# Attention chunk stage: the transposed softmax weights and maxima go through an SBUF copy before the Vector and Scalar engines use them

A Trainium2 kernel in raw Bass, reviewed for correctness before it was run.

## The reference

~~~python
import numpy as np
import jax
import jax.numpy as jnp
def _softmax(x, axis=-1):
    return jax.nn.softmax(x, axis=axis)
def _gelu(x):
    return jax.nn.gelu(x, approximate=True)
def _silu(x):
    return jax.nn.silu(x)
def _sigmoid(x):
    return jax.nn.sigmoid(x)
def _layernorm(x, axis=-1, eps=1e-05):
    m = jnp.mean(x, axis=axis, keepdims=True)
    v = jnp.var(x, axis=axis, keepdims=True)
    return (x - m) / jnp.sqrt(v + eps)
def _scatter_add(tgt, idx, src, axis=0):
    return tgt.at[idx].add(src)
def _segment_sum(src, seg, n):
    return jax.ops.segment_sum(src, seg, n)
kernel_name = 'mk_gnn_preln_d4_gnn_r8_3beef2'
def setup_inputs(seed: int=0):
    np.random.seed(seed)
    _w = jnp.asarray
    def _rec_inputs():
        import jax
        import jax.numpy as jnp
        _gk = jax.random.key(seed)
        x = -0.0005121 + 1.001 * jax.random.normal(jax.random.fold_in(_gk, 1), (6250, 64), jnp.float32)
        src = jax.random.randint(jax.random.fold_in(_gk, 2), (200000,), 0, 6250, jnp.int32)
        dst = jax.random.randint(jax.random.fold_in(_gk, 3), (200000,), 0, 6250, jnp.int32)
        _o = jnp.argsort(dst, stable=True)
        src = src[_o]
        dst = dst[_o]
        edge_attr_16 = 0.000254156 + 0.999948 * jax.random.normal(jax.random.fold_in(_gk, 11), (200000, 16), jnp.float32)
        edge_attr_64 = -6.74381e-05 + 0.999835 * jax.random.normal(jax.random.fold_in(_gk, 12), (200000, 64), jnp.float32)
        return (x, src, dst, edge_attr_16, edge_attr_64)
    x, src, dst, edge_attr_16, edge_attr_64 = _rec_inputs()
    def _L0_gnn_setup():
        import jax, jax.numpy as jnp
        import numpy as np
        N, E = (6250, 100000)
        NODE_DIM, EDGE_DIM, HEADS = (64, 16, 4)
        C = NODE_DIM // HEADS
        NEG_SLOPE = 0.2
        BN_EPS = 1e-05
        key = jax.random.key(seed)
        ks = jax.random.split(key, 12)
        glorot = lambda k, shape: jax.random.normal(k, shape, jnp.float32) * np.sqrt(2.0 / (shape[0] + shape[-1]))
        return {'x': jax.random.normal(ks[0], (N, NODE_DIM), jnp.float32), 'edge_index': jax.random.randint(ks[1], (2, E), 0, N, jnp.int32), 'edge_attr': jax.random.normal(ks[2], (E, EDGE_DIM), jnp.float32), 'W_l': glorot(ks[3], (NODE_DIM, HEADS * C)), 'b_l': jnp.zeros((HEADS * C,), jnp.float32), 'W_r': glorot(ks[4], (NODE_DIM, HEADS * C)), 'b_r': jnp.zeros((HEADS * C,), jnp.float32), 'W_e': glorot(ks[5], (EDGE_DIM, HEADS * C)), 'att': glorot(ks[6], (HEADS, C)), 'bias': jnp.zeros((HEADS * C,), jnp.float32), 'gamma': jnp.ones((NODE_DIM,), jnp.float32), 'beta': jnp.zeros((NODE_DIM,), jnp.float32)}
    _L0_gnn_all = _L0_gnn_setup()
    _L0_gnn_in = {k: v for k, v in _L0_gnn_all.items() if k in ('W_l', 'b_l', 'W_r', 'b_r', 'W_e', 'att', 'bias', 'gamma', 'beta')}
    del _L0_gnn_all
    def _L1_gnn_setup():
        import jax, jax.numpy as jnp
        import numpy as np
        N_NODES = 12500
        N_EDGES = 200000
        IN_DIM = 64
        OUT_DIM = 64
        T_STEPS = 4
        W_SCALE = 0.01
        key = jax.random.key(seed)
        k0, k1, k2, k3, k4, k5 = jax.random.split(key, 6)
        Xv = jax.random.normal(k0, (N_NODES, IN_DIM), dtype=jnp.float32)
        edge_index = jax.random.randint(k1, (2, N_EDGES), 0, N_NODES, dtype=jnp.int64)
        W1 = jax.random.normal(k2, (OUT_DIM, IN_DIM), dtype=jnp.float32) * W_SCALE
        W2 = jax.random.normal(k3, (OUT_DIM, OUT_DIM), dtype=jnp.float32) * W_SCALE
        W3 = jax.random.normal(k4, (OUT_DIM, OUT_DIM), dtype=jnp.float32) * W_SCALE
        W4 = jax.random.normal(k5, (OUT_DIM, 1), dtype=jnp.float32) * W_SCALE
        return {'Xv': Xv, 'edge_index': edge_index, 'W1': W1, 'W2': W2, 'W3': W3, 'W4': W4}
    _L1_gnn_all = _L1_gnn_setup()
    _L1_gnn_in = {k: v for k, v in _L1_gnn_all.items() if k in ('W1', 'W2', 'W3', 'W4')}
    del _L1_gnn_all
    def _L2_gnn_setup():
        import jax, jax.numpy as jnp
        import numpy as np
        N_NODES = 6250
        N_EDGES = 156250
        D_NODE = 64
        D_EDGE = 64
        M_OUT = 64
        U_OUT = 64
        key = jax.random.key(seed)
        k1, k2, k3, k4, k5, k6 = jax.random.split(key, 6)
        H = jax.random.normal(k1, (N_NODES, D_NODE), dtype=jnp.float32)
        Xe = jax.random.normal(k2, (N_EDGES, D_EDGE), dtype=jnp.float32)
        id_Xe = jax.random.randint(k3, (2, N_EDGES), 0, N_NODES, dtype=jnp.int64)
        M_W = jax.random.normal(k4, (M_OUT, D_NODE + D_EDGE), dtype=jnp.float32) * 0.05
        M_b = jnp.zeros((M_OUT,), dtype=jnp.float32)
        U_W = jax.random.normal(k5, (U_OUT, D_NODE + M_OUT), dtype=jnp.float32) * 0.05
        U_b = jnp.zeros((U_OUT,), dtype=jnp.float32)
        return {'H': H, 'Xe': Xe, 'id_Xe': id_Xe, 'M_W': M_W, 'M_b': M_b, 'U_W': U_W, 'U_b': U_b}
    _L2_gnn_all = _L2_gnn_setup()
    _L2_gnn_in = {k: v for k, v in _L2_gnn_all.items() if k in ('M_W', 'M_b', 'U_W', 'U_b')}
    del _L2_gnn_all
    def _L3_gnn_setup():
        import jax, jax.numpy as jnp
        import numpy as np
        N_NODES = 12500
        N_EDGES = 200000
        D_IN = 64
        D_OUT = 64
        K_HOPS = 2
        key = jax.random.key(seed)
        k1, k2, k3, k4 = jax.random.split(key, 4)
        x = jax.random.normal(k1, (N_NODES, D_IN), dtype=jnp.float32)
        W = jax.random.normal(k2, (D_OUT, D_IN), dtype=jnp.float32) * (1.0 / np.sqrt(D_IN))
        b = jax.random.normal(k3, (D_OUT,), dtype=jnp.float32) * 0.01
        edge_index = jax.random.randint(k4, (2, N_EDGES), 0, N_NODES, dtype=jnp.int64)
        return {'x': x, 'W': W, 'b': b, 'edge_index': edge_index}
    _L3_gnn_all = _L3_gnn_setup()
    _L3_gnn_in = {k: v for k, v in _L3_gnn_all.items() if k in ('W', 'b')}
    del _L3_gnn_all
    return {'x': x, 'src': src, 'dst': dst, 'edge_attr_16': edge_attr_16, 'edge_attr_64': edge_attr_64, 'L0_gnn_W_l': _L0_gnn_in['W_l'], 'L0_gnn_b_l': _L0_gnn_in['b_l'], 'L0_gnn_W_r': _L0_gnn_in['W_r'], 'L0_gnn_b_r': _L0_gnn_in['b_r'], 'L0_gnn_W_e': _L0_gnn_in['W_e'], 'L0_gnn_att': _L0_gnn_in['att'], 'L0_gnn_bias': _L0_gnn_in['bias'], 'L0_gnn_gamma': _L0_gnn_in['gamma'], 'L0_gnn_beta': _L0_gnn_in['beta'], 'L1_gnn_W1': _L1_gnn_in['W1'], 'L1_gnn_W2': _L1_gnn_in['W2'], 'L1_gnn_W3': _L1_gnn_in['W3'], 'L1_gnn_W4': _L1_gnn_in['W4'], 'L2_gnn_M_W': _L2_gnn_in['M_W'], 'L2_gnn_M_b': _L2_gnn_in['M_b'], 'L2_gnn_U_W': _L2_gnn_in['U_W'], 'L2_gnn_U_b': _L2_gnn_in['U_b'], 'L3_gnn_W': _L3_gnn_in['W'], 'L3_gnn_b': _L3_gnn_in['b']}
def reference(x, src, dst, edge_attr_16, edge_attr_64, L0_gnn_W_l, L0_gnn_b_l, L0_gnn_W_r, L0_gnn_b_r, L0_gnn_W_e, L0_gnn_att, L0_gnn_bias, L0_gnn_gamma, L0_gnn_beta, L1_gnn_W1, L1_gnn_W2, L1_gnn_W3, L1_gnn_W4, L2_gnn_M_W, L2_gnn_M_b, L2_gnn_U_W, L2_gnn_U_b, L3_gnn_W, L3_gnn_b):
    import jax
    import jax.numpy as jnp
    def _L0_gnn_ref(x, edge_index, edge_attr, W_l, b_l, W_r, b_r, W_e, att, bias, gamma, beta):
        import jax, jax.numpy as jnp
        import numpy as np
        N, E = (6250, 100000)
        NODE_DIM, EDGE_DIM, HEADS = (64, 16, 4)
        C = NODE_DIM // HEADS
        NEG_SLOPE = 0.2
        BN_EPS = 1e-05
        src, dst = (edge_index[0], edge_index[1])
        n = x.shape[0]
        xl = (x @ W_l + b_l).reshape(n, HEADS, C)
        xr = (x @ W_r + b_r).reshape(n, HEADS, C)
        e = (edge_attr @ W_e).reshape(-1, HEADS, C)
        g = jax.nn.leaky_relu(xl[src] + xr[dst] + e, NEG_SLOPE)
        logits = jnp.einsum('ehc,hc->eh', g, att)
        amax = jax.ops.segment_max(logits, dst, num_segments=n)
        ex = jnp.exp(logits - amax[dst])
        denom = jax.ops.segment_sum(ex, dst, num_segments=n)
        alpha = ex / (denom[dst] + 1e-16)
        msg = xl[src] * alpha[..., None]
        out = jax.ops.segment_sum(msg, dst, num_segments=n).reshape(n, HEADS * C) + bias
        mean = out.mean(axis=0)
        var = out.var(axis=0)
        out = (out - mean) * jax.lax.rsqrt(var + BN_EPS) * gamma + beta
        return jax.nn.gelu(out + x, approximate=False)
    def _L1_gnn_ref(Xv, edge_index, W1, W2, W3, W4):
        import jax, jax.numpy as jnp
        import numpy as np
        N_NODES = 12500
        N_EDGES = 200000
        IN_DIM = 64
        OUT_DIM = 64
        T_STEPS = 4
        W_SCALE = 0.01
        n = Xv.shape[0]
        row = edge_index[0]
        col = edge_index[1]
        deg = jax.ops.segment_sum(jnp.ones(row.shape, Xv.dtype), row, num_segments=n)
        w4 = W4[:, 0]
        v3 = deg[:, None] * jax.nn.relu(w4)[None, :] @ W3.T
        base = Xv @ W1.T + v3
        emb = jnp.zeros((n, W1.shape[0]), Xv.dtype)
        for _ in range(T_STEPS):
            neigh = jax.ops.segment_sum(emb[col], row, num_segments=n)
            emb = jax.nn.relu(base + neigh @ W2.T)
        return emb
    def _L2_gnn_ref(H, Xe, id_Xe, M_W, M_b, U_W, U_b):
        import jax, jax.numpy as jnp
        import numpy as np
        N_NODES = 6250
        N_EDGES = 156250
        D_NODE = 64
        D_EDGE = 64
        M_OUT = 64
        U_OUT = 64
        features = H[id_Xe[0]]
        M_in = jnp.concatenate([features, Xe], axis=1)
        Y = jax.nn.relu(M_in @ M_W.T + M_b)
        Z = jax.ops.segment_sum(Y, id_Xe[1], num_segments=H.shape[0])
        U_in = jnp.concatenate([H, Z], axis=1)
        H_next = jax.nn.relu(U_in @ U_W.T + U_b)
        return H_next
    def _L3_gnn_ref(x, W, b, edge_index):
        import jax, jax.numpy as jnp
        import numpy as np
        N_NODES = 12500
        N_EDGES = 200000
        D_IN = 64
        D_OUT = 64
        K_HOPS = 2
        n = x.shape[0]
        self_loops = jnp.arange(n, dtype=edge_index.dtype)
        row = jnp.concatenate([edge_index[0], self_loops])
        col = jnp.concatenate([edge_index[1], self_loops])
        ones = jnp.ones(row.shape[0], dtype=x.dtype)
        deg = jax.ops.segment_sum(ones, col, num_segments=n)
        deg_inv_sqrt = jnp.where(deg > 0, jax.lax.rsqrt(deg), 0.0).astype(x.dtype)
        norm = deg_inv_sqrt[row] * deg_inv_sqrt[col]
        h = x
        for _ in range(K_HOPS):
            h = jax.ops.segment_sum(norm[:, None] * h[row], col, num_segments=n)
        out = h @ W.T + b
        return jax.nn.relu(out)
    edge_index = jnp.stack([src, dst])
    h = jnp.maximum(_layernorm(x, axis=-1), 0.0)
    x = x + _L0_gnn_ref(h, edge_index, edge_attr_16, L0_gnn_W_l, L0_gnn_b_l, L0_gnn_W_r, L0_gnn_b_r, L0_gnn_W_e, L0_gnn_att, L0_gnn_bias, L0_gnn_gamma, L0_gnn_beta)
    h = jnp.maximum(_layernorm(x, axis=-1), 0.0)
    x = x + _L1_gnn_ref(h, edge_index, L1_gnn_W1, L1_gnn_W2, L1_gnn_W3, L1_gnn_W4)
    h = jnp.maximum(_layernorm(x, axis=-1), 0.0)
    x = x + _L2_gnn_ref(h, edge_attr_64, edge_index, L2_gnn_M_W, L2_gnn_M_b, L2_gnn_U_W, L2_gnn_U_b)
    h = jnp.maximum(_layernorm(x, axis=-1), 0.0)
    x = x + _L3_gnn_ref(h, L3_gnn_W, L3_gnn_b, edge_index)
    return x
_drawn_inputs = setup_inputs
def setup_inputs(seed=0):
    import zlib
    import numpy as np
    out = dict(_drawn_inputs(seed))
    spreads = {'L0_gnn_b_l': (0.0, 0.8),
     'L0_gnn_b_r': (0.0, 0.8),
     'L0_gnn_bias': (0.0, 2.0),
     'L0_gnn_gamma': (1.0, 0.2),
     'L0_gnn_beta': (0.0, 0.1),
     'L2_gnn_M_b': (0.0, 0.1),
     'L2_gnn_U_b': (0.0, 0.287)}
    factors = {'L1_gnn_W4': 3.681, 'L3_gnn_b': 31.124}
    for name, (base, spread) in spreads.items():
        noise = np.random.default_rng([zlib.crc32(name.encode()), seed]).standard_normal(out[name].shape)
        drawn = base * np.exp(spread * noise) if base else spread * noise
        out[name] = jnp.asarray(drawn.astype(out[name].dtype))
    for name, factor in factors.items():
        out[name] = (out[name] * factor).astype(out[name].dtype)
    return out
~~~

## The kernel before

This version failed with a data race:

~~~text
PsumBankConflict: PSUM bank conflict (core 0): DVE READ(att_pt) and the earlier Activation READ(att_pt) both use PSUM bank 2, partitions 0-31, and nothing orders them: the earlier instruction is Activation instruction #11 and engine DVE is only synchronized with Activation instructions through #9. Two engines may not access one 2048-byte PSUM bank within the same 32-partition quadrant at the same time, reads included and whether or not their bytes overlap (here partitions 0-127 on Activation and 0-127 on DVE): the bank is one single-ported RAM per partition and the hardware does not arbitrate. On trn2 the NEFF runs to completion and NRT reports TRAINIUM_NC_ERROR_TYPE_PSUM_COLLISION (NRT_EXEC_COMPLETED_WITH_ERR, code 1004), a colliding read can return corrupted data and a colliding Activation or DVE write is mostly dropped; measured for every pairing of a PE write, an Activation read or write and a DVE read or write in one block, clean across quadrants and across banks. Order the two with a semaphore wait, or put them on different banks. (neuron-cc's scheduler fences such pairs, in a pass concourse does not run; Tile serializes the accesses to each PSUM bank.)
Prior Instruction I-2595 : ACT Activation out=[dt.float32@att_o0_set+69:[[2044, 128], [73, 28], [1, 4]]] in=[dt.float32@att_pt_set+240:[[512, 128], [1, 28], [28, 4]], 0, 1, 0] func=ActivationFunctionType.Copy  update:S[att_top]++1
[cut]
~~~

Parts that the change does not touch are left out, as marked.

~~~python
from contextlib import ExitStack
import concourse.bass as bass
from concourse import mybir
F32 = mybir.dt.float32
BF16 = mybir.dt.bfloat16
I32 = mybir.dt.int32
F16 = mybir.dt.float16
ALU = mybir.AluOpType
ACT = mybir.ActivationFunctionType
AX_X = mybir.AxisListType.X
P = 128
D = 64
N = 6250
NT = (N + P - 1) // P
NP = NT * P
E = 200000
HEADS, C = 4, 16
G = 8
NCH = 1568
EP = NCH * P
NG = NCH // G
PAD = NP - 1
WIN = 8
HI = P // WIN
LO = NP // HI
NW = NP // WIN
ITEMS = NCH + NW - 1
IT = (ITEMS + P - 1) // P
CH = 3
CI = 784
NI = CH * CI
BIG = 3.0e38
GB, GQ = 28, 7
NQ = GB // GQ
NBT = NCH // GB
W0 = D + HEADS + 1
PER = 4 + 3 * NQ
APART = 2.0 ** 100
ZW = 1056
ZB = 14
ZR = (EP + NP) * D // (P * ZW * ZB)
BN_EPS = 1e-5
OUTSIDE = 1.0e6
# ... lines 44 to 59 left out
class Stage:
# ... lines 61 to 72 left out
    def sb(self, name, shape, dt=F32):
        return self.ctx.enter_context(self.nc.sbuf_tensor(f"{self.name}_{name}", shape, dt))
    def ps(self, name, shape, dt=F32):
        return self.ctx.enter_context(self.nc.psum_tensor(f"{self.name}_{name}", shape, dt))
    def sem(self, name):
        self.sems.append(self.ctx.enter_context(self.nc.semaphore(f"{self.name}_{name}")))
        return self.sems[-1]
    def gather_sem(self, g, name):
        return g.top.ctx.enter_context(self.nc.semaphore(f"{self.name}_{name}"))
    def block(self):
        return self.nc.Block()
def spread(ap, shape):
    return ap.to_broadcast(shape)
def constants(nc, g, top):
    g.ident = top.sb("ident", [P, P])
    g.ones = top.sb("ones", [P, P])
# ... lines 89 to 142 left out
def node_table(nc, g, name, src, w, width, bias_row, outs, norm=True, after=None):
    with Stage(nc, name) as st:
# ... lines 145 to 154 left out
        PT = 4
        PW = 512 // width
        tg = [range(a, min(a + PT, NT)) for a in range(0, NT, PT)]
        wg = [range(a, min(a + PW, NT)) for a in range(0, NT, PW)]
        with st.block() as block:
# ... lines 160 to 173 left out
            def _(pe):
# ... lines 175 to 180 left out
                K = D if bias_row is None else D + 1
# ... lines 182 to 202 left out
        if after is not None:
            after(nc, g, st, res)
def segment_ends(nc, g, top):
    g.last_row = top.sb("last_row", [P, NT], I32)
    g.carry_row = top.sb("carry_row", [P, NT], I32)
# ... lines 208 to 270 left out
def expand_rows(nc, g, st, res):
    TB = NCH // 14
# ... lines 273 to 305 left out
                    .then_inc(s_tg, 16)
            pool.wait_ge(s_x, 4)
            pool.wait_ge(s_ix, 1)
            for t in range(NT):
                nc.gpsimd.indirect_dma_start(out=g.xe, in_=res[:, t, D:2 * D], in_offset=None,
                                             out_offset=bass.IndirectOffsetOnAxis(ap=sc_row[:, t:t + 1], axis=0))\
                    .then_inc(s_sc, 16)
            pool.wait_ge(s_tg, 16 * 14)
            pool.wait_ge(s_sc, 16 * NT)
def attention_chunks(nc, g):
    with Stage(nc, "att") as st:
        R, GH = 2, GB * HEADS
        dst_i = st.sb("dst_i", [P, NCH], I32)
        dst = st.sb("dst", [P, NCH])
        we = st.sb("we", [16, D])
        att = st.sb("att", [P, D])
        ix = [st.sb(f"ix{s}", [P, GB], I32) for s in range(R)]
        ends = [st.sb(f"ends{s}", [GH, P + 2], I32) for s in range(R)]
        dall = [st.sb(f"dall{k}", [P, GQ, P], I32) for k in range(NQ)]
        ea = [st.sb(f"ea{k}", [16, GQ * P]) for k in range(NQ)]
        xe = [st.sb(f"xe{k}", [P, GQ, D]) for k in range(NQ)]
        S = [st.sb(f"S{s}", [P, GB, P]) for s in range(R)]
        gl = [st.sb(f"gl{s}", [P, GB, D]) for s in range(R)]
        t1 = st.sb("t1", [P, GQ, D])
        t2 = st.sb("t2", [P, GQ, D])
        L = [st.sb(f"L{s}", [P, HEADS, GB]) for s in range(R)]
        apart = st.sb("apart", [GH, P + 1])
        fw = st.sb("fw", [GH, P])
        top_ = st.sb("top", [GH, P])
        ex = st.sb("ex", [GH, P])
        msg = [st.sb(f"msg{s}", [P, GB, W0]) for s in range(R)]
        o = [st.sb(f"o{s}", [P, GB, W0 + HEADS]) for s in range(R)]
        pl = [st.ps(f"pl{k}", [P, 512]) for k in range(2)]
        pt = st.ps("pt", [P, 512])
        pm = [st.ps(f"pm{k}", [P, 512]) for k in range(2)]
        LT = pt[0:GH, 0:P]
        exb = pt[:, P:P + GH].rearrange("p (h c) -> p c h", h=HEADS)
        topb = pt[:, P + GH:P + 2 * GH].rearrange("p (h c) -> p c h", h=HEADS)
        s_c, s_k, s_one, s_step = (st.sem(k) for k in ("c", "k", "one", "step"))
        s_S, s_mm, s_t1, s_L, s_LT, s_sub, s_exp, s_back, s_exm, s_msg, s_sum, s_ev, s_top = (st.sem(k) for k in (
            "S", "mm", "t1", "L", "LT", "sub", "exp", "back", "exm", "msg", "sum", "ev", "top"))
        s_ix, s_ends, s_out = ([st.sem(f"{k}{s}") for s in range(R)] for k in ("ix", "ends", "out"))
        s_dall, s_ea, s_xe = ([st.sem(f"{k}{q}") for q in range(NQ)] for k in ("dall", "ea", "xe"))
        s_gl = [[st.gather_sem(g, f"gl{s}{k}") for k in range(NQ)] for s in range(R)]
        with st.block() as block:
            @block.sync
            def _(sp):
                sp.dma_start(dst_i[:, :], g.d["dst_cols"]).then_inc(s_c, 16)
                sp.dma_start(we[:, :], g.d["L0_W_e"]).then_inc(s_c, 16)
                sp.dma_start(att[:, :], g.d["L0_att"].partition_broadcast(P)).then_inc(s_c, 16)
                sp.wait_ge(s_c, 48)
                sp.sem_inc(s_k, 1)
            @block.vector
            def _(dve):
                dve.wait_ge(s_k, 1)
                nc.vector.tensor_copy(dst[:, :], dst_i[:, :]).then_inc(s_one, 1)
                for s in range(R):
                    nc.vector.memset(msg[s][:, :, :], 1.0).then_inc(s_one, 1)
        with st.block() as block:
            @block.sync
            def _(sp):
                def turn(i):
                    for s in range(R):
                        c0 = (i * R + s) * GB
                        for k in range(NQ):
                            wait_reuse(sp, s_gl[s][k], i * (16 * GQ))
                        sp.dma_start(ix[s][:, :], g.d["src_cols"][:, bass.ds(c0, GB)]).then_inc(s_ix[s], 16)
                        if not (isinstance(i, int) and i == 0):
                            sp.wait_ge(s_sub, i * R + (s - 1))
                        for h in range(HEADS):
                            sp.dma_start(ends[s][h * GB:(h + 1) * GB, :], g.d["dst_edges"][bass.ds(c0, GB), :])\
                                .then_inc(s_ends[s], 16)
                        for k in range(NQ):
                            first = isinstance(i, int) and i * R + s == 0
                            if not first:
                                sp.wait_ge(s_S, i * (R * NQ) + (s * NQ + k - NQ + 1))
                            sp.dma_start(dall[k][:, :, :].rearrange("p g e -> p (g e)"),
                                         g.d["dst"][bass.ds((c0 + k * GQ) * P, GQ * P)].partition_broadcast(P))\
                                .then_inc(s_dall[k], 16)
                            if not first:
                                sp.wait_ge(s_mm, i * (R * NQ) + (s * NQ + k - NQ + 1))
                            sp.dma_start(ea[k][:, :], g.d["ea16T"][:, bass.ds((c0 + k * GQ) * P, GQ * P)])\
                                .then_inc(s_ea[k], 16)
# ... lines 389 to 392 left out
            def _(pool):
                def turn(i):
                    for s in range(R):
                        pool.wait_ge(s_ix[s], i * 16 + 16)
                        for k in range(NQ):
                            if not (isinstance(i, int) and i == 0):
                                pool.wait_ge(s_msg, i * (R * NQ) + (s * NQ + k + 1 - R * NQ))
                            for j in range(GQ):
                                c = k * GQ + j
                                nc.gpsimd.indirect_dma_start(
                                    out=gl[s][:, c, :], out_offset=None, in_=g.tab_l,
                                    in_offset=bass.IndirectOffsetOnAxis(ap=ix[s][:, c:c + 1], axis=0))\
                                    .then_inc(s_gl[s][k], 16)
                repeat(pool, NBT // R, turn)
            @block.tensor
            def _(pe):
                def group(i, s, k):
                    n = i * (R * NQ) + (s * NQ + k)
                    if not (isinstance(n, int) and n < 2):
                        pe.wait_ge(s_t1, n - 1)
                    pe.wait_ge(s_ea[k], i * (16 * R) + (16 * s + 16))
                    for j in range(GQ):
                        nc.tensor.matmul(pl[k % 2][:, j * D:(j + 1) * D], ea[k][:, j * P:(j + 1) * P], we[:, :],
                                         start=True, stop=False)
                        if j == 0:
                            pe.wait_ge(s_S, n + 1)
                            pe.wait_ge(s_xe[k], i * (16 * R) + (16 * s + 16))
                        mm = nc.tensor.matmul(pl[k % 2][:, j * D:(j + 1) * D], S[s][:, k * GQ + j, :], xe[k][:, j, :],
                                              start=False, stop=True)
                    mm.then_inc(s_mm, 1)
                def scores(b, s):
                    pe.wait_ge(s_L, b + 1)
                    nc.tensor.transpose(LT, L[s][:, :, :].rearrange("p h c -> p (h c)"), g.ident[:, :]).then_inc(s_LT, 1)
                def back(b):
                    wait_reuse(pe, s_msg, b * NQ)
                    wait_reuse(pe, s_exm, b)
                    wait_reuse(pe, s_top, b)
                    pe.wait_ge(s_exp, b + 1)
                    nc.tensor.transpose(pt[:, P:P + GH], ex[:, :], g.ident[0:GH, 0:GH])
                    nc.tensor.transpose(pt[:, P + GH:P + 2 * GH], top_[:, :], g.ident[0:GH, 0:GH]).then_inc(s_back, 1)
                def sums(b, s):
                    pe.wait_ge(s_exm, b + 1)
                    for k in range(NQ):
                        n = b * NQ + k
                        if not (isinstance(n, int) and n < 2):
                            pe.wait_ge(s_ev, n - 1)
                        pe.wait_ge(s_msg, n + 1)
                        for j in range(GQ):
                            mm = nc.tensor.matmul(pm[k % 2][:, j * W0:(j + 1) * W0], S[s][:, k * GQ + j, :],
                                                  msg[s][:, k * GQ + j, :], start=True, stop=True)
                        mm.then_inc(s_sum, 1)
                def turn(i):
                    for s in range(R):
                        b = i * R + (s - 1)
                        before = not (isinstance(b, int) and b < 0)
                        if before:
                            scores(b, 1 - s)
                        group(i, s, 0)
                        if before:
                            back(b)
                        group(i, s, 1)
                        group(i, s, 2)
                        if before:
                            sums(b, 1 - s)
                        group(i, s, 3)
                repeat(pe, NBT // R, turn)
                scores(NBT - 1, (NBT - 1) % 2)
                back(NBT - 1)
                sums(NBT - 1, (NBT - 1) % 2)
            @block.vector
            def _(dve):
                v = nc.vector
                def same(i, s, k):
                    n = i * (R * NQ) + (s * NQ + k)
                    if not (isinstance(i, int) and i == 0):
                        dve.wait_ge(s_sum, n + (1 - R * NQ))
                    dve.wait_ge(s_dall[k], i * (16 * R) + (16 * s + 16))
                    v.tensor_tensor(S[s][:, k * GQ:(k + 1) * GQ, :], dall[k][:, :, :],
                                    spread(dst[:, bass.ds((i * R + s) * GB + k * GQ, GQ)].unsqueeze(2), [P, GQ, P]),
                                    ALU.is_equal).then_inc(s_S, 1)
                def logits(i, s, k):
                    n = i * (R * NQ) + (s * NQ + k)
                    step = InOrder(dve, s_step, i * (R * PER) + (s * PER + 4 + 3 * k))
                    dve.wait_ge(s_mm, n + 1)
                    dve.wait_ge(s_gl[s][k], i * (16 * GQ) + 16 * GQ)
                    v.tensor_tensor(t1[:, :, :], pl[k % 2][:, 0:GQ * D].rearrange("p (c d) -> p c d", d=D),
                                    gl[s][:, k * GQ:(k + 1) * GQ, :], ALU.add).then_inc(s_t1, 1)
                    dve.wait_ge(s_t1, n + 1)
                    step(v.scalar_tensor_tensor(out=t2[:, :, :], in0=t1[:, :, :], scalar=0.2, in1=t1[:, :, :],
                                                op0=ALU.mult, op1=ALU.max))
                    step(v.tensor_tensor(t2[:, :, :], t2[:, :, :], spread(att[:, :].unsqueeze(1), [P, GQ, D]),
                                         ALU.mult))
                    step(v.tensor_reduce(L[s][:, :, k * GQ:(k + 1) * GQ].rearrange("p h g -> p g h"),
                                          t2[:, :, :].rearrange("p g (h c) -> p g h c", c=C), AX_X, ALU.add))
                    if k == NQ - 1:
                        dve.sem_inc(s_L, 1)
                def softmax(b, i16, s, base):
                    step = InOrder(dve, s_step, base)
                    dve.wait_ge(s_ends[s], i16)
                    step(v.tensor_tensor(apart[:, :], ends[s][:, 0:P + 1], ends[s][:, 1:P + 2], ALU.subtract))
                    step(v.tensor_scalar(apart[:, :], apart[:, :], APART, None, ALU.mult))
                    dve.wait_ge(s_LT, b + 1)
                    wait_reuse(dve, s_exp, b)
                    step(v.tensor_tensor_scan(fw[:, :], apart[:, 0:P], LT, -BIG, ALU.add, ALU.max))
                    wait_reuse(dve, s_back, b)
                    step(v.tensor_tensor_scan(top_[:, ::-1], apart[:, 1:P + 1][:, ::-1], fw[:, ::-1], -BIG,
                                              ALU.add, ALU.max))
                    v.tensor_tensor(fw[:, :], LT, top_[:, :], ALU.subtract).then_inc(s_sub, 1)
                def messages(b, s):
                    dve.wait_ge(s_back, b + 1)
                    for k in range(NQ):
                        v.tensor_tensor(
                            msg[s][:, k * GQ:(k + 1) * GQ, 0:D].rearrange("p g (h c) -> p g h c", c=C),
                            gl[s][:, k * GQ:(k + 1) * GQ, :].rearrange("p g (h c) -> p g h c", c=C),
                            spread(exb[:, k * GQ:(k + 1) * GQ, :].unsqueeze(3), [P, GQ, HEADS, C]), ALU.mult)\
                            .then_inc(s_msg, 1)
                def turn(i):
                    for s in range(R):
                        b = i * R + (s - 1)
                        before = not (isinstance(b, int) and b < 0)
                        same(i, s, 0)
                        if before:
                            softmax(b, i * (16 * HEADS) + 16 * HEADS * s, 1 - s, i * (R * PER) + (s * PER))
                        else:
                            v.memset(apart[:, :], 0.0).then_inc(s_step, 4)
                        logits(i, s, 0)
                        same(i, s, 1)
                        if before:
                            messages(b, 1 - s)
                        logits(i, s, 1)
                        same(i, s, 2)
                        logits(i, s, 2)
                        same(i, s, 3)
                        logits(i, s, 3)
                repeat(dve, NBT // R, turn)
                softmax(NBT - 1, 16 * HEADS * (NBT // R), (NBT - 1) % 2, NBT * PER)
                messages(NBT - 1, (NBT - 1) % 2)
            @block.scalar
            def _(act):
                def batch(b, s, i):
                    act.wait_ge(s_sub, b + 1)
                    wait_reuse(act, s_back, b)
                    nc.scalar.activation(ex[:, :], fw[:, :], ACT.Exp).then_inc(s_exp, 1)
                    wait_reuse(act, s_out[s], i * 16)
                    act.wait_ge(s_back, b + 1)
                    nc.scalar.activation(msg[s][:, :, D:D + HEADS], exb, ACT.Copy).then_inc(s_exm, 1)
                    nc.scalar.activation(o[s][:, :, W0:W0 + HEADS], topb, ACT.Copy).then_inc(s_top, 1)
                    for k in range(NQ):
                        act.wait_ge(s_sum, b * NQ + (k + 1))
                        nc.scalar.activation(o[s][:, k * GQ:(k + 1) * GQ, 0:W0],
                                             pm[k % 2][:, 0:GQ * W0].rearrange("p (c w) -> p c w", w=W0), ACT.Copy)\
                            .then_inc(s_ev, 1)
                    act.wait_ge(s_ev, b * NQ + NQ)
                    act.wait_ge(s_top, b + 1)
                    act.dma_start(g.tot0[:, bass.ds(b * GB, GB), :], o[s][:, :, :]).then_inc(s_out[s], 16)
                def turn(i):
                    for s in range(R):
                        batch(i * R + s, s, i)
                repeat(act, NBT // R, turn)
                for s in range(R):
                    act.wait_ge(s_out[s], 16 * (NBT // R))
def sum_chunks(nc, g, name, W, wb):
    with Stage(nc, name) as st:
        R = 2
        SB = G // 2
        dst_i = st.sb("dst_i", [P, NCH], I32)
        dst = st.sb("dst", [P, NCH])
        dall = [st.sb(f"dall{s}", [P, G, P], I32) for s in range(R)]
        S = [st.sb(f"S{s}", [P, G, P]) for s in range(R)]
        gl = [st.sb(f"gl{s}", [P, G, D]) for s in range(R)]
        msg = [st.sb(f"msg{s}", [P, G, W]) for s in range(R)]
        o = [st.sb(f"o{s}", [P, G, W]) for s in range(R)]
        pm = [st.ps(f"pm{s}", [P, 2, 512]) for s in range(R)]
        s_c, s_k, s_one, s_go = (st.sem(k) for k in ("c", "k", "one", "go"))
        s_da, s_S, s_msg, s_mm, s_ev, s_out = ([st.sem(f"{k}{s}") for s in range(R)] for k in
                                               ("da", "S", "msg", "mm", "ev", "out"))
        s_gl = [st.gather_sem(g, f"gl{s}") for s in range(R)]
        src = st.sb("src", [P, NCH], I32)
# ... lines 571 to 576 left out
        with st.block() as block:
# ... lines 578 to 585 left out
            def _(dve):
                dve.wait_ge(s_k, 1)
                nc.vector.tensor_copy(dst[:, :], dst_i[:, :]).then_inc(s_one, 1)
                for s in range(R):
                    nc.vector.memset(msg[s][:, :, :], 1.0).then_inc(s_one, 1)
        with st.block() as block:
            @block.sync
            def _(sp):
                def turn(i):
                    for s in range(R):
                        c0 = (i * R + s) * G
                        wait_reuse(sp, s_S[s], i)
                        sp.dma_start(dall[s][:, :, :].rearrange("p g e -> p (g e)"),
                                     g.d["dst"][bass.ds(c0 * P, G * P)].partition_broadcast(P)).then_inc(s_da[s], 16)
# ... lines 600 to 603 left out
            def _(dve):
                def turn(i):
                    for s in range(R):
                        c0 = (i * R + s) * G
                        wait_reuse(dve, s_mm[s], i)
                        dve.wait_ge(s_da[s], i * 16 + 16)
                        nc.vector.tensor_tensor(
                            S[s][:, :, :], dall[s][:, :, :],
                            spread(dst[:, bass.ds(c0, G)].unsqueeze(2), [P, G, P]), ALU.is_equal)\
                            .then_inc(s_S[s], 1)
                        dve.wait_ge(s_mb[s], i + 1)
                        dve.wait_ge(s_gl[s], i * (16 * G) + 16 * G)
                        nc.vector.tensor_tensor(t1[s][:, :, :], pb[s][:, :, :], gl[s][:, :, :], ALU.add)\
                            .then_inc(s_t1[s], 1)
                repeat(dve, NG // R, turn)
            @block.tensor
            def _(pe):
                def edge_part(i, s):
                    wait_reuse(pe, s_t1[s], i)
                    pe.wait_ge(s_ea[s], i * 16 + 16)
                    for j in range(G):
# ... lines 625 to 627 left out
                def turn(i):
                    for s in range(R):
                        edge_part(i, s)
                    for s in range(R):
                        wait_reuse(pe, s_ev[s], i)
                        pe.wait_ge(s_S[s], i + 1)
                        pe.wait_ge(s_msg[s], i + 1)
                        for j in range(G):
                            mm = nc.tensor.matmul(pm[s][:, j // SB, (j % SB) * W:(j % SB + 1) * W],
                                                  S[s][:, j, :], msg[s][:, j, :], start=True, stop=True)
                        mm.then_inc(s_mm[s], 1)
                repeat(pe, NG // R, turn)
            @block.scalar
            def _(act):
                def turn(i):
                    for s in range(R):
                        wait_reuse(act, s_mm[s], i)
                        act.wait_ge(s_t1[s], i + 1)
                        nc.scalar.activation(msg[s][:, :, :], t1[s][:, :, :], ACT.Relu).then_inc(s_msg[s], 1)
                    for s in range(R):
                        c0 = (i * R + s) * G
                        wait_reuse(act, s_out[s], i * 16)
                        act.wait_ge(s_mm[s], i + 1)
                        nc.scalar.activation(
                            o[s][:, :, :].rearrange("p (a b) w -> p a (b w)", a=2),
                            pm[s][:, :, 0:SB * W], ACT.Copy).then_inc(s_ev[s], 1)
                        act.wait_ge(s_ev[s], i + 1)
                        act.dma_start(tot_rows(g, c0, W), o[s][:, :, :]).then_inc(s_out[s], 16)
                repeat(act, NG // R, turn)
# ... lines 657 to 659 left out
            def _(pool):
                def turn(i):
                    for s in range(R):
                        wait_reuse(pool, s_t1[s], i)
                        nc.gpsimd.tensor_copy(ixs[s][:, :], src[:, bass.ds((i * R + s) * G, G)])\
                            .then_inc(s_ix[s], 1)
# ... lines 666 to 675 left out
def combine_chunks(nc, g, name, W, U):
    tot = g.tot64.rearrange("p c w -> (p c) w")
    carries = g.car64
    B = 14
    BP = NCH // B
    with Stage(nc, name) as st:
        lrow = st.sb("lrow", [BP, B, W])
        LT = st.sb("LT", [W, NCH])
# ... lines 684 to 686 left out
        CT = st.sb("CT", [W, NCH])
        crow = st.sb("crow", [BP, B, W])
        zero = st.sb("zero", [1, W])
        V = st.sb("V", [P, NT, W])
# ... lines 691 to 694 left out
        with st.block() as block:
# ... lines 696 to 703 left out
            def _(pe):
                pe.wait_ge(s_l, 16)
                for b in range(B):
                    if b >= 2:
                        pe.wait_ge(s_tc, b - 1)
                    nc.tensor.transpose(pt[b % 2][0:W, 0:BP], lrow[:, b, :], g.ident[0:BP, 0:BP]).then_inc(s_t, 1)
            @block.vector
            def _(dve):
                for b in range(B):
                    dve.wait_ge(s_t, b + 1)
                    nc.vector.tensor_copy(LT[:, b * BP:(b + 1) * BP], pt[b % 2][0:W, 0:BP]).then_inc(s_tc, 1)
                step = InOrder(dve, s_d)
                dve.wait_ge(s_m, 32)
# ... lines 717 to 727 left out
        with st.block() as block:
# ... lines 729 to 736 left out
            def _(dve):
                for b in range(B):
                    dve.wait_ge(s_t, B + b + 1)
                    nc.vector.tensor_copy(crow[:, b, :], pt[b % 2][0:BP, 0:W]).then_inc(s_tc, 1)
            @block.sync
            def _(sp):
# ... lines 743 to 763 left out
def combine_softmax(nc, g, name, U):
    tot = g.tot0.rearrange("p c w -> (p c) w")
    B = 14
    BP = NCH // B
    W, WM = W0, W0 + HEADS
    with Stage(nc, name) as st:
        lrow = st.sb("lrow", [BP, B, WM])
        lmax = st.sb("lmax", [BP, B, W])
        LT = st.sb("LT", [W, NCH])
        LM = st.sb("LM", [W, NCH])
# ... lines 774 to 776 left out
        CM = st.sb("CM", [W, NCH])
        f1 = st.sb("f1", [W, NCH])
        CT = st.sb("CT", [W, NCH])
        crow = st.sb("crow", [BP, B, WM])
        zero = st.sb("zero", [1, WM])
        V = st.sb("V", [P, NT, WM])
# ... lines 783 to 789 left out
        with st.block() as block:
# ... lines 791 to 798 left out
            def _(pe):
                pe.wait_ge(s_l, 16)
                for b in range(2 * B):
# ... lines 802 to 805 left out
                    a = lrow[:, b, 0:W] if b < B else lmax[:, b - B, :]
                    nc.tensor.transpose(pt[b % 2][0:W, 0:BP], a, g.ident[0:BP, 0:BP]).then_inc(s_t, 1)
            @block.vector
            def _(dve):
# ... lines 810 to 818 left out
                for b in range(2 * B):
                    dve.wait_ge(s_t, b + 1)
                    to = LT if b < B else LM
                    v.tensor_copy(to[:, b % B * BP:(b % B + 1) * BP], pt[b % 2][0:W, 0:BP]).then_inc(s_tc, 1)
                dve.wait_ge(s_m, 32)
                step(v.tensor_tensor(m[:, :], mi[:, :], mp[:, :], ALU.not_equal))
# ... lines 825 to 905 left out
def attention_update(nc, g, U):
    with Stage(nc, "bn") as st:
# ... lines 908 to 918 left out
        with st.block() as block:
# ... lines 920 to 925 left out
            def _(dve):
# ... lines 927 to 939 left out
                step(v.tensor_reduce(part[:, :], sq[:, :, :].rearrange("p t d -> p d t"), AX_X, ALU.add))
                dve.wait_ge(s_mm, 1)
                step(v.tensor_scalar(mean[:, :], ps[:, 0:D], 1.0 / N, None, ALU.mult))
                step(v.tensor_tensor(o[:, :, :], o[:, :, :], node(mean[:, :]), ALU.subtract))
                step(v.tensor_tensor(sq[:, :, :], o[:, :, :], vbc, ALU.mult))
                step(v.tensor_tensor(sq[:, :, :], sq[:, :, :], sq[:, :, :], ALU.mult))
                step(v.tensor_reduce(part[:, :], sq[:, :, :].rearrange("p t d -> p d t"), AX_X, ALU.add))
                dve.wait_ge(s_mm, 2)
                step(v.tensor_scalar(var[:, :], ps[:, D:2 * D], 1.0 / N, BN_EPS, ALU.mult, ALU.add))
                dve.wait_ge(s_a, 1)
# ... lines 950 to 957 left out
            def _(pe):
                pe.wait_ge(s_d, 6)
                nc.tensor.matmul(ps[:, 0:D], g.ones[:, :], part[:, :], start=True, stop=True).then_inc(s_mm, 1)
                pe.wait_ge(s_d, 11)
                nc.tensor.matmul(ps[:, D:2 * D], g.ones[:, :], part[:, :], start=True, stop=True).then_inc(s_mm, 1)
            @block.scalar
            def _(act):
# ... lines 965 to 968 left out
def item_columns(nc, g, st0):
# ... lines 970 to 974 left out
    with Stage(nc, "items") as st:
# ... lines 976 to 1030 left out
        with st.block() as block:
# ... lines 1032 to 1045 left out
            def _(dve):
# ... lines 1047 to 1056 left out
                for k, to in enumerate((g.vals[:, :, 0], g.lo[:, :])):
                    for n, r in enumerate(range(0, IT, 4)):
                        m = min(4 * P, NI - r * P)
                        dve.wait_ge(s_t, k * 5 + n + 1)
                        v.tensor_copy(to[:, r * P:r * P + m],
                                      pt[(k * 5 + n) % 2][:, :, :].rearrange("p k e -> p (k e)")[:, 0:m]).then_inc(s_tc, 1)
                dve.wait_ge(s_b, 32)
                step(v.tensor_tensor(near[:, :], cur[:, :], near[:, :], ALU.is_equal))
# ... lines 1065 to 1086 left out
def build_counts(nc, g):
    J, H, NB, TURNS = 14, 2, 4, CI // 28
    with Stage(nc, "cnt") as st:
# ... lines 1090 to 1113 left out
        with st.block() as block:
            @block.vector
            def _(dve):
                def turn(i):
                    for h in range(H):
                        for c in range(CH):
                            n0 = i * (H * J) + (c * CI + h * J)
                            if not (isinstance(i, int) and i == 0):
                                dve.wait_ge(s_mm[c], i * (H * J) + (h * J + J - H * J))
                            nc.vector.tensor_tensor(
                                ohv[c][h][:, :, :, :], spread(c_row2[:, :, :].unsqueeze(1), [P, J, P, 2]),
# ... lines 1125 to 1132 left out
            def _(pe):
                def turn(i):
                    for h in range(H):
                        for k in range(J):
                            for c in range(CH):
# ... lines 1138 to 1147 left out
                                nc.tensor.matmul(pc[c][m % 2][:, 0:LO], ohv[c][h][:, k, :, 1], acc[c][(m - 1) % NB][:, :],
                                                 start=False, stop=True).then_inc(s_mm[c], 1)
                repeat(pe, TURNS, turn)
            @block.scalar
            def _(act):
                def turn(i):
                    for m in range(H * J):
                        for c in range(CH):
                            wait_reuse(act, s_st[c][m % NB], i * (16 * (H * J // NB)) + 16 * (m // NB))
                            act.wait_ge(s_mm[c], i * (H * J) + (m + 1))
                            nc.scalar.activation(acc[c][m % NB][:, :], pc[c][m % 2][:, 0:LO], ACT.Copy)\
                                .then_inc(s_acc[c], 1)
# ... lines 1160 to 1173 left out
        with st.block() as block:
            @block.sync
            def _(sp):
                for c in range(CH - 1):
                    row = sp.value_load(g.joinw[0:1, c:c + 1], min_val=0, max_val=(NW - 1) * P)
                    sp.dma_start(old[c][:, :], g.A[bass.ds(row, P), :]).then_inc(s_old, 16)
                    sp.wait_ge(s_sum, c + 1)
                    sp.dma_start(g.A[bass.ds(row, P), :], old[c][:, :]).then_inc(s_join, 16)
                    sp.wait_ge(s_join, 16 * (c + 1))
            @block.vector
            def _(dve):
                for c in range(CH - 1):
                    dve.wait_ge(s_old, 16 * (c + 1))
                    nc.vector.scalar_tensor_tensor(out=old[c][:, :], in0=acc[c][NB - 1][:, :], scalar=g.joink[:, c:c + 1],
                                                   in1=old[c][:, :], op0=ALU.mult, op1=ALU.add).then_inc(s_sum, 1)
def transpose_counts(nc, g):
    KB = 4
    gr = [range(a, min(a + KB, NT)) for a in range(0, NT, KB)]
    NK, NB = len(gr), 7
    per = {0: (NK + 1) // 2, 1: NK // 2}
    R = 2
    with Stage(nc, "tr") as st:
# ... lines 1196 to 1217 left out
        with st.block() as block:
# ... lines 1219 to 1225 left out
            def _(pe):
                def body(s, n, dt):
                    first = isinstance(dt, int) and dt == 0
                    pe.wait_ge(s_in[s], n * 16 + 16)
                    for k, r in enumerate(gr):
                        if k == 0:
                            wait_reuse(pe, s_ev[0], dt * per[0])
                            wait_reuse(pe, s_ev[1], dt * per[1])
                        elif k >= NB:
                            e = (k - NB) % 2
                            pe.wait_ge(s_ev[e], dt * per[e] + ((k - NB) // 2 + 1))
                        for m, q in enumerate(r):
                            block_ = a[s][:, q * P:(q + 1) * P]
# ... lines 1239 to 1246 left out
            def evacuate(eng, copy, e):
                def body(s, n, dt):
                    wait_reuse(eng, s_st[s], n * 16)
                    for k in range(e, NK, 2):
                        r = gr[k]
                        eng.wait_ge(s_pe, dt * NK + k + 1)
                        copy(at[s][:, r[0]:r[-1] + 1, :], pb[k % NB][:, 0:len(r) * P]
                             .rearrange("p (m e) -> p m e", e=P)).then_inc(s_ev[e], 1)
                    if e:
                        eng.wait_ge(s_ev[0], dt * per[0] + per[0])
                        eng.wait_ge(s_ev[1], dt * per[1] + per[1])
                        eng.dma_start(g.AT[bass.ds(dt * P, P), :], at[s][:, :, :].rearrange("p t e -> p (t e)"))\
                            .then_inc(s_st[s], 16)
# ... lines 1260 to 1289 left out
def layer1(nc, g):
    PASSES = 3
    R = 7
    HB = 8
    with Stage(nc, "l1") as st:
# ... lines 1295 to 1340 left out
        TB = 7
# ... lines 1342 to 1423 left out
def node_product(nc, g, name, srcs, w, out, post=None):
    K = D * len(srcs)
# ... lines 1426 to 1491 left out
def layer2(nc, g):
    node_table(nc, g, "tab2", g.h, g.d["L2_MhT"], D, g.d["L2_Mb"], [g.tab_l])
    sum_chunks(nc, g, "sum2", D, wb=g.d["L2_MxT"])
    with Stage(nc, "l2") as st:
        Z = st.sb("Z", [P, NT, D])
# ... lines 1497 to 1499 left out
def layer3(nc, g):
    R = 2
    with Stage(nc, "l3") as st:
# ... lines 1503 to 1530 left out
        for hop in range(2):
# ... lines 1532 to 1556 left out
            with st.block() as block:
                @block.sync
                def _(sp):
                    def body(i, s, dt):
                        wait_reuse(sp, s_mm[s], i + b[s])
                        sp.dma_start(at[s][:, :], g.AT[bass.ds(dt * P, P), :]).then_inc(s_in[s], 16)
                    tiles(sp, body)
                @block.tensor
                def _(pe):
                    def body(i, s, dt):
                        wait_reuse(pe, s_y[s], i + b[s])
                        pe.wait_ge(s_in[s], (i + b[s]) * 16 + 16)
                        for q in range(NT):
                            mm = nc.tensor.matmul(pn[s][:, 0:3 * D], at[s][:, q * P:(q + 1) * P], Eq[:, q, :],
                                                  start=(q == 0), stop=(q == NT - 1))
                        mm.then_inc(s_mm[s], 1)
                    tiles(pe, body)
                @block.vector
                def _(dve):
                    def body(i, s, dt):
                        dve.wait_ge(s_mm[s], i + b[s] + 1)
                        dve.sem_inc(s_go, 1)
                        yv = y[:, :, :].rearrange("p t d -> p (t d)")[:, bass.ds(dt * D, D)]
# ... lines 1580 to 1591 left out
def scratch(nc, g):
    def dram(name, shape, dt=F32):
        return nc.dram_tensor(name, shape, dt).ap()
# ... lines 1595 to 1700 left out
def kernel(**inputs):
# ... lines 1702 to 1705 left out
    for name, a in lay_out(inputs).items():
        arrays[f"in_{name}"] = a
        d[name] = nc.dram_tensor(f"in_{name}", a.shape, mybir.dt.from_np(a.dtype), kind="ExternalInput").ap()
    out = nc.dram_tensor("out_x", (N, D), F32, kind="ExternalOutput").ap()
# ... lines 1710 to 1713 left out
~~~

## The change

The stage transposes exponentials and segment maxima back to edge-major layout in the PSUM bank `pt`. Instead of letting the Vector and Scalar engines both read that bank, the Scalar engine copies the 224 columns once into a new SBUF tile `xb`. The message products, the weight columns and the maxima columns then read `xb`. A new semaphore `s_xb` announces the copy and also frees the bank for the next score transpose, so the reuse waits move from the Tensor engine to the Scalar engine.

~~~diff
--- before.py
+++ after.py
@@ -332,19 +332,20 @@
         apart = st.sb("apart", [GH, P + 1])
         fw = st.sb("fw", [GH, P])
         top_ = st.sb("top", [GH, P])
         ex = st.sb("ex", [GH, P])
+        xb = st.sb("xb", [P, 2 * GH])
         msg = [st.sb(f"msg{s}", [P, GB, W0]) for s in range(R)]
         o = [st.sb(f"o{s}", [P, GB, W0 + HEADS]) for s in range(R)]
         pl = [st.ps(f"pl{k}", [P, 512]) for k in range(2)]
         pt = st.ps("pt", [P, 512])
         pm = [st.ps(f"pm{k}", [P, 512]) for k in range(2)]
         LT = pt[0:GH, 0:P]
-        exb = pt[:, P:P + GH].rearrange("p (h c) -> p c h", h=HEADS)
-        topb = pt[:, P + GH:P + 2 * GH].rearrange("p (h c) -> p c h", h=HEADS)
+        exb = xb[:, 0:GH].rearrange("p (h c) -> p c h", h=HEADS)
+        topb = xb[:, GH:2 * GH].rearrange("p (h c) -> p c h", h=HEADS)
         s_c, s_k, s_one, s_step = (st.sem(k) for k in ("c", "k", "one", "step"))
-        s_S, s_mm, s_t1, s_L, s_LT, s_sub, s_exp, s_back, s_exm, s_msg, s_sum, s_ev, s_top = (st.sem(k) for k in (
-            "S", "mm", "t1", "L", "LT", "sub", "exp", "back", "exm", "msg", "sum", "ev", "top"))
+        s_S, s_mm, s_t1, s_L, s_LT, s_sub, s_exp, s_back, s_xb, s_exm, s_msg, s_sum, s_ev, s_top = (st.sem(k) for k in (
+            "S", "mm", "t1", "L", "LT", "sub", "exp", "back", "xb", "exm", "msg", "sum", "ev", "top"))
         s_ix, s_ends, s_out = ([st.sem(f"{k}{s}") for s in range(R)] for k in ("ix", "ends", "out"))
         s_dall, s_ea, s_xe = ([st.sem(f"{k}{q}") for q in range(NQ)] for k in ("dall", "ea", "xe"))
         s_gl = [[st.gather_sem(g, f"gl{s}{k}") for k in range(NQ)] for s in range(R)]
         with st.block() as block:
@@ -420,14 +421,12 @@
                         mm = nc.tensor.matmul(pl[k % 2][:, j * D:(j + 1) * D], S[s][:, k * GQ + j, :], xe[k][:, j, :],
                                               start=False, stop=True)
                     mm.then_inc(s_mm, 1)
                 def scores(b, s):
+                    wait_reuse(pe, s_xb, b)
                     pe.wait_ge(s_L, b + 1)
                     nc.tensor.transpose(LT, L[s][:, :, :].rearrange("p h c -> p (h c)"), g.ident[:, :]).then_inc(s_LT, 1)
                 def back(b):
-                    wait_reuse(pe, s_msg, b * NQ)
-                    wait_reuse(pe, s_exm, b)
-                    wait_reuse(pe, s_top, b)
                     pe.wait_ge(s_exp, b + 1)
                     nc.tensor.transpose(pt[:, P:P + GH], ex[:, :], g.ident[0:GH, 0:GH])
                     nc.tensor.transpose(pt[:, P + GH:P + 2 * GH], top_[:, :], g.ident[0:GH, 0:GH]).then_inc(s_back, 1)
                 def sums(b, s):
@@ -498,9 +497,9 @@
                     step(v.tensor_tensor_scan(top_[:, ::-1], apart[:, 1:P + 1][:, ::-1], fw[:, ::-1], -BIG,
                                               ALU.add, ALU.max))
                     v.tensor_tensor(fw[:, :], LT, top_[:, :], ALU.subtract).then_inc(s_sub, 1)
                 def messages(b, s):
-                    dve.wait_ge(s_back, b + 1)
+                    dve.wait_ge(s_xb, b + 1)
                     for k in range(NQ):
                         v.tensor_tensor(
                             msg[s][:, k * GQ:(k + 1) * GQ, 0:D].rearrange("p g (h c) -> p g h c", c=C),
                             gl[s][:, k * GQ:(k + 1) * GQ, :].rearrange("p g (h c) -> p g h c", c=C),
@@ -533,9 +532,14 @@
                     act.wait_ge(s_sub, b + 1)
                     wait_reuse(act, s_back, b)
                     nc.scalar.activation(ex[:, :], fw[:, :], ACT.Exp).then_inc(s_exp, 1)
                     wait_reuse(act, s_out[s], i * 16)
+                    wait_reuse(act, s_msg, b * NQ)
+                    wait_reuse(act, s_exm, b)
+                    wait_reuse(act, s_top, b)
                     act.wait_ge(s_back, b + 1)
+                    nc.scalar.activation(xb[:, :], pt[:, P:P + 2 * GH], ACT.Copy).then_inc(s_xb, 1)
+                    act.wait_ge(s_xb, b + 1)
                     nc.scalar.activation(msg[s][:, :, D:D + HEADS], exb, ACT.Copy).then_inc(s_exm, 1)
                     nc.scalar.activation(o[s][:, :, W0:W0 + HEADS], topb, ACT.Copy).then_inc(s_top, 1)
                     for k in range(NQ):
                         act.wait_ge(s_sum, b * NQ + (k + 1))
~~~

## The check

The check is the build for the chip, then a run in the instruction-level simulator with its race detector on. The run must end, and the outputs must be finite and agree with the reference within bounds. The ways it can end:

A. it passes
B. a data race: two accesses to the same memory (SBUF, PSUM or DRAM) that nothing orders, a PSUM bank conflict among them
C. a semaphore race: a wait that different increments can meet, or an increment or clear that is not ordered with a wait and can change what the wait sees
D. deadlock or hang: instructions wait on each other for ever, whether the build finds the cycle, the simulator stops, or the run times out
E. NaN or inf turns up in an output or on the way
F. wrong values: finite, but they differ from the reference by more than the check allows
G. a read of memory that was never written or still holds another tile's data, or an access out of bounds
H. the build refuses the kernel: no space, an operand or instruction that the hardware rules do not allow, or a check of the builder such as low-precision accumulation
I. the chip stops the program with an error

## The review, before the run

**Bank `pt`, highest risk.** It has four kinds of access: the PE write of `LT`, the DVE reads of `LT`, the PE write of columns 128 to 351, and the ACT read into `xb`. The Trainium skill's PSUM page says that two engines on one bank and quadrant collide even when both only read. Every pair therefore needs an order.
- PE `scores(b)` against the ACT copy of b-1: `wait_reuse(pe, s_xb, b)`. The copy of b-1 raises `s_xb` to b, so the count is exact.
- PE `scores(b)` against the DVE reads of b-1: those reads end at `s_sub` = b. The exponential, `s_exp` and `back(b-1)` follow, all before `scores(b)` in PE order.
- DVE `softmax(b)` against the ACT copy of b-1: DVE waits `s_LT` >= b+1, and the transpose that raises it ran after the `s_xb` wait.
- PE `back(b)` against DVE: `pe.wait_ge(s_exp, b + 1)` follows `s_sub` = b+1, which sits on the last `LT` read.
- ACT copy b against DVE `LT` reads of b and b+1: the former end before `s_sub`, and the latter start only after `scores(b+1)`, which needs `s_xb` = b+1.
- `exb` and `topb` are now views of `xb`, so `messages` and the two small ACT copies no longer touch the bank.

**`xb`, single buffered.** ACT overwrites it after `s_msg` >= 4b, `s_exm` >= b and `s_top` >= b. `messages(b-1)` leaves `s_msg` at exactly 4b. Readers wait `s_xb` >= b+1 on both DVE and ACT. The same-engine read is covered by `act.wait_ge(s_xb, b + 1)`.

**Waits removed.** DVE no longer waits on `s_back` in `messages`, which also protected `msg[s]` from `sums(b-2)`. ACT waits `s_back` >= b+1 before it raises `s_xb`, and `sums(b-2)` precedes `back(b)` on PE, so the order carries over. `top_` and `ex` keep their own `s_back` waits.

**Deadlock.**
- First trips: PE `scores(0)`, group (0,1,0), `back(0)`; ACT exponential, copy, `exm`; DVE `messages(0)`; PE `sums(0)`. No step needs a later one.
- In general `scores(b)` comes after `sums(b-1)`, which waited `s_exm` >= b, so its `s_xb` wait is already met.
- ACT's new `s_msg` wait is met before `softmax(b)` can raise `s_sub`.
- The tail, b = 55, uses `s_xb` 55 and 56; ACT makes 56 copies.

**Semaphore races.** Only ACT raises `s_xb`. ACT cannot reach count b+2 before `s_sub` = b+2, which DVE raises after `messages(b)`. No wait can be overtaken.

**Other buffers, found safe.**
- `pl`: PE waits `s_t1` >= n-1.
- `pm`: PE waits `s_ev` >= n-1; one matmul per column range; 7 × 69 = 483 columns fit a bank.
- `ends`: 64 per batch against `i16`.
- `dall`, `ea`: n-3 matches the use four groups earlier.
- `S`: `s_sum` >= n-7.
- `s_step`: 4 + 3 × 4 = `PER`.

**Shapes and space.** `xb` is [128, 224], and the two transposes write all 224 columns on all 128 partitions, so nothing unwritten is read. Five PSUM banks are in use as before. `xb` adds 896 bytes per partition to about 131.5 KB in this stage. The name "xb" serves both a tile and a semaphore, as "t1" and "top" already do.

**Numerics.** The extra step is an fp32 Copy, so the values are unchanged.

**Least trusted place.** The earlier run stopped in batch 0, so everything from `sums(0)` through `combine_softmax` and later stages is untested by that run, and much of it is not shown. In the visible parts, such as the alternating DVE and ACT evacuation in `transpose_counts`, PE waits order each bank's readers.

Chances: A 0.74, B 0.09, C 0.02, D 0.03, E 0.02, F 0.06, G 0.01, H 0.02, I 0.01.

Forecast: A

## The result

The version passed the check.

## Why

The earlier run decides where the weight lies. Its error paired an Activation read of `att_pt` at offset 240 (`P + GH`, the old `topb`) with a DVE read of the same bank. By reading, the DVE side is the old `messages`. It took `exb` from `pt` after `dve.wait_ge(s_back, b + 1)`, the event that also released ACT's two copies. The softmax reads of `LT` were already behind `sums`, whose later `s_ev` waits follow the `topb` copy in ACT order.

**That pair is gone.** `exb = xb[:, 0:GH]` and `topb = xb[:, GH:2 * GH]` move three readers to SBUF. The only ACT read left in the bank is `nc.scalar.activation(xb[:, :], pt[:, P:P + 2 * GH], ACT.Copy).then_inc(s_xb, 1)`. DVE touches the bank only through `LT`.

**Bank order around one batch.**
- DVE's last `LT` read raises `s_sub`.
- The exponential waits for that and raises `s_exp`.
- `back(b)` waits `pe.wait_ge(s_exp, b + 1)` and raises `s_back`.
- ACT then copies and raises `s_xb`.
- The next `scores` holds `wait_reuse(pe, s_xb, b)`, and DVE's next `LT` read waits `s_LT`.

Each engine takes the bank in turn, so the three waits removed from `back` have nothing left to guard there.

**`xb` itself.** DVE reads it after `dve.wait_ge(s_xb, b + 1)` and ACT after `act.wait_ge(s_xb, b + 1)`. It is overwritten only after `wait_reuse(act, s_msg, b * NQ)`, `s_exm` and `s_top`. `messages(b-1)` leaves `s_msg` at 4b, so the count is exact. ACT makes 56 copies (`NBT` = 1568 / 28) and the last wait asks for 56.

**`msg[s]`.** `messages` lost its own `s_back` wait. Before ACT raises `s_xb` it has waited `act.wait_ge(s_back, b + 1)`. On PE, `sums(b-2)` stands before `back(b)`, so the old contents have been read.

**No cycle.** `sums(b-1)` stands before `scores(b)` and waits `s_exm` >= b. ACT raises that after the copy of b-1, so the new wait in `scores` is already met.

**Slips that could break it** (not run):
- Leaving `s_back` in `messages` would let DVE read `xb` while ACT is still writing it, and in the first batch before it is written at all.
- Dropping `act.wait_ge(s_xb, b + 1)` would leave ACT's own read of `xb` without a completion wait.

Not settled by the evidence: which guards carry weight. By reading, the `s_xb` wait in `scores` is implied by `s_exm` in `sums`. The `s_msg` wait is implied too: ACT's last `s_sum` wait in batch b-1 asks for 4b, and PE raises that only after `sums(b-1)` has waited `s_msg` >= 4b. No run of the changed kernel has left either out. The pass also covers the later stages only as a whole.

## On a chip

The PSUM page says the hardware neither arbitrates nor stalls on a bank conflict, so a chip run depends on the same semaphore chain that the race detector accepted. The ScalarE page measures the hardware `Exp` as off by up to 165 ULP on inputs in [1, 2), while the inputs here are differences from a maximum, and nothing shown compares the simulator's value with it. Nothing shown measures the time that the extra Scalar-engine copy costs.

## The review in hindsight

The forecast was right. The deciding step was listing every access to the `pt` bank and noting that "`exb` and `topb` are now views of `xb`, so `messages` and the two small ACT copies no longer touch the bank". That left one ACT reader, and the review ordered it against PE and DVE pair by pair.

It also followed the protection that the removed `s_back` wait in `messages` had given `msg[s]`, and showed that it carries over through ACT. That is the easiest loss to overlook in this change.

One claim was left unargued: "The earlier run stopped in batch 0". The message names `att_o0`, which every even batch writes, and numbers the read Activation instruction #11. With seven activations in each batch, batch 2 would reach its maxima copy as the stage's seventeenth activation, so the number points to batch 0 if it counts from the stage's start or before. The message does not say where the count begins.

## What to carry to other kernels

When one PSUM bank holds several regions, order its accesses by bank and quadrant, reads against reads included: two engines released by the same semaphore to read that bank are not ordered by it and can collide, and the earlier run was refused for such a pair. Copying the region once to SBUF on one engine leaves one reader of that region to order, but each consumer needs a wait for the copy's arrival, and the copy's reuse must be ordered after every consumer. When a wait is removed or renamed, list every buffer it protected and find the chain that protects each one now.
